# A change to a kernel

A Trainium2 kernel in raw Bass. Each change is traced through the code before it is run; then its result is given, and at the end why.

## The inputs

From the reference program:

~~~python
kernel_name = 'mk_flamingo_gated_d1_seqx_r4_0e3946'
~~~

The reference program's inputs, by name, type and shape:

~~~text
x: float32 [4, 512, 512]
ctx_2048: float32 [4, 512, 512]
g_xattn: float32 [1]
g_ffn: float32 [1]
L0_ffn_gate_w: float32 [16, 512]
L0_ffn_gate_b: float32 [16]
L0_ffn_w1: float32 [16, 352, 512]
L0_ffn_b1: float32 [16, 352]
L0_ffn_w2: float32 [16, 512, 352]
L0_ffn_b2: float32 [16, 512]
L0_ffn_w3: float32 [16, 352, 512]
L0_ffn_b3: float32 [16, 352]
L0_ffn_ws1: float32 [704, 512]
L0_ffn_bs1: float32 [704]
L0_ffn_ws2: float32 [512, 704]
L0_ffn_bs2: float32 [512]
L0_ffn_ws3: float32 [704, 512]
L0_ffn_bs3: float32 [704]
~~~

## The kernel

This version passes the check below.

~~~python
from contextlib import ExitStack
import concourse.bass as bass
from concourse import mybir
F32 = mybir.dt.float32
F32R = mybir.dt.float32r
I32 = mybir.dt.int32
ALU = mybir.AluOpType
ACT = mybir.ActivationFunctionType
AX = mybir.AxisListType
P = 128
NB = 4
BT = 512
NT = BT // P
T = NB * BT
D = 512
KC = D // P
E = 16
TOP_K = 6
H = 352
HS = 704
HID = E * H + HS
CH = -(-HID // P)
W = 3 * D + 2
UNIT = 32
UPC = P // UNIT
UNITS = CH * UPC
UE = H // UNIT
SPARE_B1 = 2.0 ** 7
BIAS_ROW = HID - (CH - 1) * P
STEPS = CH * NB
BODY = 2 * NB
EARLY = 3
LOOPS = (STEPS - EARLY) // BODY
FP8_MAX = 448.0
ACT_EPS = 1e-4
W_EPS = 1e-6
LN_EPS = 1e-5
EXP_MASK = 0x7F800000
FP8_LEAST = 2.0 ** -6
FP8_ROUND = 1.5 * 2.0 ** 20
ABSENT = -1e30
TAKEN = -3e38
T_USES = 2 * NT
SC = 4
GCH = 7 + 2 * NT
X_USES = NT + 1
def build(nc, t):
    assert H % UNIT == 0 and HS % UNIT == 0 and CH % 2 == 0
    with ExitStack() as ctx:
        def sb(name, shape, dt=F32):
            return ctx.enter_context(nc.sbuf_tensor(name + "_sb", shape, dt))
        def sem(name):
            return ctx.enter_context(nc.semaphore(name))
        xT_hi = sb("xT_hi", [P, KC, T], F32R)
        xT_lo = sb("xT_lo", [P, KC, T], F32R)
        y = sb("y", [P, T // P, D])
        ident = sb("ident", [P, P])
        gate_raw = sb("gate_raw", [P, KC, E])
        gate_hi = sb("gate_hi", [P, KC, P], F32R)
        gate_lo = sb("gate_lo", [P, KC, P], F32R)
        gate_bias = sb("gate_bias", [P, E])
        tanh_g = sb("tanh_g", [P, 2])
        const_half = sb("const_half", [P, 2, NT])
        bias_h = sb("bias_h", [P, 2, 2])
        w_raw = sb("w_raw", [P, W])
        w_hi = [sb(f"w_hi{j}", [P, 3 * D], F32R) for j in range(2)]
        w_lo = [sb(f"w_lo{j}", [P, 3 * D], F32R) for j in range(2)]
        c_bc = sb("c_bc", [P, NB, BT])
        sh = sb("silu_h32", [P, 4, BT])
        silu, h32 = sh[:, 0:2, :], sh[:, 2:4, :]
        h_hi = [sb(f"h_hi{j}", [P, BT], F32R) for j in range(2)]
        h_lo = [sb(f"h_lo{j}", [P, BT], F32R) for j in range(2)]
        ctx_v = sb("ctx_v", [P, KC * D])
        ctx_m = c_bc[:].rearrange("p b n -> p (b n)")
        ctx_hi = sb("ctx_hi", [P, KC, D], F32R)
        ctx_lo = sb("ctx_lo", [P, KC, D], F32R)
        ctx_s = sb("ctx_s", [P, 4, 16])
        xa = sb("xa", [P, NT, D])
        xm = sh
        xs = sb("xs", [P, 4, 16])
        a_hi, a_lo = h_hi, h_lo
        xb = sb("xb", [P, NT, D])
        stat = sb("stat", [P, 2, NT, 6])
        mv = sb("mv", [P, 2, NT, 2])
        rs = sb("rs", [P, 5, 2, NT])
        score = sb("score", [E, BT])
        gt = sb("gt", [P, 3, NT, E])
        biased = sb("biased", [P, 2, NT, E + 2])
        top8 = sb("top8", [P, NT, 8])
        g1 = sb("g1", [P, 3, NT])
        cw = sb("cw", [P, NT, E + 1])
        cwT = sb("cwT", [E + 1, BT])
        cexp = nc.dram_tensor("cexp", [UNITS, T], F32).ap()
        bank = [ctx.enter_context(nc.psum_tensor(f"bank{i}", [P, 512], F32)) for i in range(8)]
        psA, psB, psY = bank[0:2], bank[2:4], bank[4:6]
        psT = bank[6], bank[7], bank[1], bank[3]
        psX = bank[4:6]
        def expert_banks(first):
            return (psT, psX) if first else (psT[0:2] + tuple(psX), psT[0:2])
        S = {}
        for n in ("gates_in", "x_in", "ctx_in", "set_up", "tanh_done", "gate_hi_done", "gate_lo_done",
                  "cmax", "call", "cscale", "cv", "cm", "cq", "cdq", "chi", "clo",
                  "st1", "st2", "aggr", "powd", "rstd", "xn1", "xn2", "amax", "xsc", "xv", "xmg", "xq", "xdq",
                  "tp1", "tp2", "t_hi1", "t_hi2", "psT_free", "xmm", "psX_free", "gmm", "gtp", "gch", "gexp", "cwd",
                  "gsub", "cwtp", "cwt_free", "cstored",
                  "w_in", "w_hi_done", "w_lo_done", "a_ready", "b_ready", "silu_done",
                  "sc_done", "h_done", "hi_done", "lo_done", "y_ready", "y_free", "stored"):
            S[n] = sem(n)
        SEED, SEEDED = 1, ("tp1", "tp2", "xmm", "gtp", "cwt_free", "psT_free", "psX_free")
        c_in = [sem(f"c_in{b}") for b in range(NB)]
        block = ctx.enter_context(nc.Block())
        def val(k, o, per=1, extra=0):
            return k * (BODY * per) + (o * per + extra)
        @block.sync
        def _(sp):
            sp.sem_inc(S["cstored"], 16 * SEED)
            sp.dma_start(ctx_v[:].rearrange("p (c n) -> p c n", c=KC),
                         t["ctxT"][0].rearrange("(c p) n -> p c n", p=P)).then_inc(S["ctx_in"], 16)
            sp.dma_start(y[:, 0:NT, :], t["x"][0:BT].rearrange("(n p) d -> p n d", p=P)).then_inc(S["x_in"], 16)
            sp.dma_start(ident[:], t["ident"]).then_inc(S["gates_in"], 16)
            sp.dma_start(gate_raw[:], t["gate_wT"].rearrange("(c p) e -> p c e", p=P)).then_inc(S["gates_in"], 16)
            sp.dma_start(tanh_g[:, 0:1], t["g_xattn"].partition_broadcast(P)).then_inc(S["gates_in"], 16)
            sp.dma_start(tanh_g[:, 1:2], t["g_ffn"].partition_broadcast(P)).then_inc(S["gates_in"], 16)
            sp.dma_start(gate_bias[:], t["gate_b"].partition_broadcast(P)).then_inc(S["gates_in"], 16)
            sp.dma_start(w_raw[:], t["w_all"][0]).then_inc(S["w_in"], 16)
            x_t = t["x"].rearrange("(b n p) d -> b p n d", p=P, n=NT)
            ctx_t = t["ctxT"].rearrange("b (c p) n -> b p c n", p=P)
            ctx_dst = ctx_v[:].rearrange("p (c n) -> p c n", c=KC)
            def spread_c(b):
                sp.wait_ge(S["cwt_free"], SEED + b + 1)
                cols = bass.ds(b * BT, BT)
                sp.dma_start(cexp[0:E * UE, cols].rearrange("(e u) n -> e u n", u=UE),
                             cwT[0:E, :].unsqueeze(1).broadcast_to([E, UE, BT])).then_inc(S["cstored"], 16)
                sp.dma_start(cexp[E * UE:UNITS, cols].rearrange("(e u) n -> e u n", e=1),
                             cwT[E:E + 1, :].unsqueeze(1).broadcast_to([1, UNITS - E * UE, BT])
                             ).then_inc(S["cstored"], 16)
            for b in range(1, NB):
                sp.wait_ge(S["x_in"], 16 * b)
                sp.dma_start(y[:, b * NT:(b + 1) * NT, :], x_t[b]).then_inc(S["x_in"], 16)
            def load_ctx(b):
                sp.wait_ge(S["clo"], b)
                sp.dma_start(ctx_dst, ctx_t[bass.ds(b, 1)].squeeze(0)).then_inc(S["ctx_in"], 16)
            load_ctx(1)
            with sp.Fori(2, NB) as b:
                load_ctx(b)
                spread_c(b - 2)
            spread_c(NB - 2)
            def load_c(g, b):
                src = cexp[bass.ds(g * UPC, UPC), b * BT:(b + 1) * BT]
                sp.dma_start(c_bc[:, b, :], src.unsqueeze(1).broadcast_to([UPC, UNIT, BT])
                             ).then_inc(c_in[b], 16)
            sp.wait_ge(S["w_lo_done"], 1)
            sp.dma_start(w_raw[:], t["w_all"][1]).then_inc(S["w_in"], 16)
            sp.wait_ge(S["cstored"], 16 * SEED + 32 * (NB - 1))
            sp.wait_ge(S["cq"], 4 * NB)
            for b in range(NB - 1):
                load_c(0, b)
            spread_c(NB - 1)
            sp.wait_ge(S["cstored"], 16 * SEED + 32 * NB)
            load_c(0, NB - 1)
            def step(k, o):
                b, g = o % NB, k * 2 + o // NB
                sp.wait_ge(S["sc_done"], val(k, o, 1, 1))
                load_c(g + 1, b)
                if b == 2:
                    sp.wait_ge(S["w_lo_done"], g + 2)
                    sp.dma_start(w_raw[:], t["w_all"][bass.ds(g + 2, 1)].squeeze(0)).then_inc(S["w_in"], 16)
            step(0, 0)
            step(0, 1)
            with sp.Fori(0, LOOPS) as k:
                for o in range(2, BODY + 2):
                    step(k, o)
            for o in range(BODY * LOOPS + 2, STEPS - NB):
                sp.wait_ge(S["sc_done"], o + 1)
                load_c(o // NB + 1, o % NB)
            for b in range(NB):
                sp.wait_ge(c_in[b], 16 * CH)
                own = cexp[0:E * UE, b * BT:(b + 1) * BT].rearrange("(e u) n -> e u n", u=UE)[:, 0, :]
                sp.dma_start(c_bc[BIAS_ROW:BIAS_ROW + E, b, :], own).then_inc(c_in[b], 16)
            out_t = t["out"].rearrange("(b n p) d -> b p n d", p=P, n=NT)
            for b in range(NB - 1):
                sp.wait_ge(S["y_free"], 2 + NT * (STEPS - NB + b + 1))
                sp.dma_start(out_t[b], y[:, b * NT:(b + 1) * NT, :]).then_inc(S["stored"], 16)
            for i in range(NT):
                sp.wait_ge(S["y_free"], 2 + NT * (STEPS - 1) + i + 1)
                sp.dma_start(out_t[NB - 1][:, i, :], y[:, (NB - 1) * NT + i, :]).then_inc(S["stored"], 16)
            sp.wait_ge(S["stored"], 16 * (NB - 1 + NT))
        def wait_apart(e, name, value):
            register = e.to_reg(value)
            e.wait_ge(S["set_up"], 5)
            e.wait_ge(S[name], register)
        def half(v, h):
            n = KC * D // 2
            return v[:, h * n:(h + 1) * n]
        xa16 = xa[:].rearrange("p i (c n) -> p (i c) n", n=P)
        def prep(e, name, b, n, per):
            e.wait_ge(S[name], b * per + n + (SEED if name in SEEDED else 0))
        def rounds(e, round_):
            round_(0, True, False, True)
            with e.Fori(1, NB - 1) as r:
                round_(r, True, True, True)
            round_(NB - 1, True, True, False)
            round_(NB, False, True, False)
        @block.gpsimd
        def _(pool):
            pool.memset(const_half[:], -0.5).then_inc(S["set_up"], 1)
            pool.memset(biased[:], ABSENT).then_inc(S["set_up"], 1)
            pool.memset(gate_hi[:].bitcast(F32), 0.0).then_inc(S["set_up"], 1)
            pool.memset(gate_lo[:].bitcast(F32), 0.0).then_inc(S["set_up"], 1)
            pool.memset(mv[:], 1.0).then_inc(S["set_up"], 1)
            pool.wait_ge(S["set_up"], 5)
            def power(r):
                wait_apart(pool, "aggr", r + 1)
                pool.tensor_scalar(rs[:, 0], mv[:, :, :, 1], LN_EPS, None, ALU.add).then_inc(S["powd"], 1)
                prep(pool, "powd", r, 1, 2)
                pool.tensor_tensor(rs[:, 1], rs[:, 0], const_half[:], ALU.pow).then_inc(S["powd"], 1)
            def split_lo(g, j):
                pool.wait_ge(S["w_hi_done"], 2 * g + 2)
                pool.tensor_tensor(w_lo[j][:], w_raw[:, 0:3 * D], w_hi[j][:].bitcast(F32), ALU.subtract
                                   ).then_inc(S["w_lo_done"], 1)
            def grid_x(r, i):
                prep(pool, "xmg", r, 3 + i // 2, 4)
                for k, op in ((0, ALU.add), (2, ALU.subtract)):
                    for j in (i, i + 1):
                        if k:
                            prep(pool, "xq", r, 2 * i + j - i + 1, 2 * NT)
                        pool.tensor_tensor(xa[:, j, :], xa[:, j, :], xm[:, j, :], op).then_inc(S["xq"], 1)
            def grid_ctx(r, h):
                v, m = half(ctx_v, h), half(ctx_m, h)
                prep(pool, "cm", r, 3 + h, 4)
                pool.tensor_tensor(v, v, m, ALU.add).then_inc(S["cq"], 1)
                prep(pool, "cq", r, 2 * h + 1, 4)
                pool.tensor_tensor(v, v, m, ALU.subtract).then_inc(S["cq"], 1)
            def step(k, o, last=False):
                b, j = o % NB, o % 2
                pool.wait_ge(S["silu_done"], val(k, o, 1, 1))
                pool.wait_ge(c_in[b], (k * 2 + o // NB + 1 + (1 if last else 0)) * 16)
                pool.tensor_tensor(silu[:, j, :], silu[:, j, :], c_bc[:, b, :], ALU.mult).then_inc(S["sc_done"], 1)
                if b == 2 and not last:
                    split_lo(k * 2 + o // NB + 1, (o // NB + 1) % 2)
            def scale_x(r):
                prep(pool, "xsc", r, SC, SC)
                pool.tensor_tensor(xa16, xa16, xs[:, 2, :].unsqueeze(2).broadcast_to([P, 16, P]), ALU.mult
                                   ).then_inc(S["xv"], 1)
            def round_(r, first, second, after):
                if first:
                    wait_apart(pool, "cmax", r + 1)
                    pool.partition_all_reduce(ctx_s[:, 1, :], ctx_s[:, 0, :], P, bass.bass_isa.ReduceOp.max
                                              ).then_inc(S["call"], 1)
                if not second:
                    power(r)
                if not first:
                    split_lo(0, 0)
                if first:
                    if second:
                        scale_x(r)
                    grid_ctx(r, 0)
                if second:
                    power(r + 1)
                if first:
                    grid_ctx(r, 1)
                    grid_x(r, 0)
                if not second:
                    power(r + 1)
                if first:
                    grid_x(r, 2)
                else:
                    for o in range(EARLY):
                        step(0, o)
            rounds(pool, round_)
            with pool.Fori(0, LOOPS) as k:
                for o in range(EARLY, BODY + EARLY):
                    step(k, o)
            for o in range(BODY * LOOPS + EARLY, STEPS):
                step(0, o, last=o >= STEPS - NB)
        @block.scalar
        def _(act):
            def copy(out, in_):
                return nc.scalar.activation(out, in_, ACT.Copy)
            def split_hi(j):
                copy(bias_h[:, j, :], w_raw[:, 3 * D:W]).then_inc(S["w_hi_done"], 1)
                copy(w_hi[j][:], w_raw[:, 0:3 * D]).then_inc(S["w_hi_done"], 1)
            def blockwise(x, scale, q):
                for c in q:
                    v = x[:, c * P:(c + 1) * P]
                    last = nc.scalar.activation(v, v, ACT.Copy, scale=scale[:, c:c + 1])
                return last
            xa_flat = xa[:].rearrange("p i d -> p (i d)")
            def normalise(dst, n, half, i):
                nc.scalar.activation(dst[:, i, :], y[:, bass.ds(n * NT + i, 1), :].squeeze(1), ACT.Identity,
                                     bias=rs[:, 4, half, i:i + 1], scale=rs[:, 3, half, i:i + 1]
                                     ).then_inc(S["xn2" if half else "xn1"], 1)
            def silu_(k, o):
                act.wait_ge(S["a_ready"], val(k, o, 1, 1))
                if o > 1:
                    act.wait_ge(S["h_done"], val(k, o, 1, -1))
                nc.scalar.activation(silu[:, o % 2, :], psA[o % 2][:], ACT.Silu, bias=bias_h[:, (o // NB) % 2, 0:1]
                                     ).then_inc(S["silu_done"], 1)
            def split_next(k, o):
                g = k * 2 + o // NB
                act.wait_ge(S["w_in"], g * 16 + 32)
                if o > 1:
                    act.wait_ge(S["y_ready"], g * (NB * NT))
                split_hi((o // NB + 1) % 2)
            def hidden_hi(k, o):
                act.wait_ge(S["h_done"], val(k, o, 1, 1))
                if o > 1:
                    act.wait_ge(S["y_ready"], val(k, o, NT, -NT))
                copy(h_hi[o % 2][:], h32[:, o % 2, :]).then_inc(S["hi_done"], 1)
            def round_(r, first, second, after):
                b = r - 1
                psE, psG = expert_banks(first)
                def attention_hi(b, i):
                    prep(act, "tp1", b, i + 1, NT)
                    act.wait_ge(S["xmm"], SEED + b * NT + max(i - 1, 0))
                    copy(a_hi[i % 2][:], psT[i][:]).then_inc(S["t_hi1"], 1)
                def scale_ctx(h):
                    if h == 0:
                        prep(act, "cscale", r, SC, SC)
                    blockwise(ctx_v, ctx_s[:, 2, :], range(8 * h, 8 * h + 8)).then_inc(S["cv"], 1)
                def unscale_ctx(h):
                    prep(act, "cq", r, 2 * h + 2, 4)
                    blockwise(ctx_v, ctx_s[:, 3, :], range(8 * h, 8 * h + 8)).then_inc(S["cdq"], 1)
                if second:
                    attention_hi(b, 2)
                if first:
                    if not second:
                        scale_ctx(0)
                        scale_ctx(1)
                    prep(act, "rstd", r, 5, 5)
                    act.wait_ge(S["tp1"], SEED + r * NT)
                    for i in range(NT):
                        normalise(xa, r, 0, i)
                    if second:
                        scale_ctx(0)
                        attention_hi(b, 3)
                        scale_ctx(1)
                else:
                    attention_hi(b, 3)
                    silu_(0, 0)
                if not second:
                    act.wait_ge(S["gates_in"], 16 * 5)
                    nc.scalar.activation(tanh_g[:], tanh_g[:], ACT.Tanh).then_inc(S["tanh_done"], 1)
                    act.wait_ge(S["set_up"], 5)
                    copy(gate_hi[:, :, 0:E], gate_raw[:]).then_inc(S["gate_hi_done"], 1)
                    act.wait_ge(S["w_in"], 16)
                    split_hi(0)
                if first:
                    unscale_ctx(0)
                if second:
                    prep(act, "rstd", r + 1, 5, 5)
                    act.wait_ge(S["tp2"], SEED + b * NT)
                    for i in range(NT):
                        normalise(xb, b, 1, i)
                    for i in range(NT):
                        prep(act, "tp2", b, i + 1, NT)
                        copy(xT_hi[:, :, bass.ds(b * BT + i * P, P)],
                             psE[i][:].rearrange("p (c n) -> p c n", c=KC)).then_inc(S["t_hi2"], 1)
                if not first:
                    act.wait_ge(S["xmm"], SEED + NB * NT)
                    hidden_hi(0, 0)
                    silu_(0, 1)
                    hidden_hi(0, 1)
                if first:
                    unscale_ctx(1)
                    prep(act, "cdq", r, 2, 2)
                    act.wait_ge(S["xmm"], SEED + r * NT)
                    copy(ctx_hi[:].rearrange("p c n -> p (c n)"), ctx_v[:]).then_inc(S["chi"], 1)
                def unscale_x(i):
                    prep(act, "xq", r, 4 * (i // 2) + 3 + i % 2, 2 * NT)
                    blockwise(xa_flat, xs[:, 3, :], range(i * KC, (i + 1) * KC)).then_inc(S["xdq"], 1)
                if first:
                    unscale_x(0)
                    unscale_x(1)
                if second:
                    prep(act, "gmm", b, 1, 1)
                    act.wait_ge(S["gtp"], SEED + b)
                    copy(score[:], psG[0][0:E, :]).then_inc(S["psX_free"], 1)
                if first:
                    attention_hi(r, 0)
                    attention_hi(r, 1)
                if second:
                    prep(act, "gsub", b, 1, 1)
                    nc.scalar.activation(gt[:, 1], gt[:, 0], ACT.Exp).then_inc(S["gexp"], 1)
                if first:
                    unscale_x(2)
                    unscale_x(3)
                else:
                    split_next(0, 1)
                    silu_(0, 2)
                if second:
                    prep(act, "cwtp", b, 1, 1)
                    act.wait_ge(S["cstored"], 16 * SEED + b * 32)
                    copy(cwT[:], psT[0][0:E + 1, :]).then_inc(S["cwt_free"], 1)
            rounds(act, round_)
            def step(k, o, last=False):
                silu_(k, o)
                if o % NB == 1 and not last:
                    split_next(k, o)
                hidden_hi(k, o)
            hidden_hi(0, EARLY - 1)
            with act.Fori(0, LOOPS) as k:
                for o in range(EARLY, BODY + EARLY):
                    step(k, o)
            for o in range(BODY * LOOPS + EARLY, STEPS):
                step(0, o, last=o >= STEPS - NB)
        @block.vector
        def _(dve):
            V = nc.vector
            for n in SEEDED:
                dve.sem_inc(S[n], SEED)
            dve.wait_ge(S["set_up"], 5)
            def scales(s, name, b):
                prep(dve, name, b, 1, SC)
                V.reciprocal(s[:, 2, :], s[:, 1, :]).then_inc(S[name], 1)
                V.tensor_scalar(s[:, 3, :], s[:, 1, :], 1.0 / FP8_MAX, None, ALU.mult).then_inc(S[name], 1)
                prep(dve, name, b, 2, SC)
                V.tensor_scalar(s[:, 2, :], s[:, 2, :], FP8_MAX, None, ALU.mult).then_inc(S[name], 1)
                prep(dve, name, b, SC, SC)
            def magic(v, m, name, b):
                for h in range(2):
                    V.tensor_scalar(half(m, h).bitcast(I32), half(v, h).bitcast(I32), EXP_MASK, None,
                                    ALU.bitwise_and).then_inc(S[name], 1)
                for h in range(2):
                    prep(dve, name, b, 1 + h, 4)
                    V.tensor_scalar(half(m, h), half(m, h), FP8_LEAST, FP8_ROUND, ALU.max, ALU.mult
                                    ).then_inc(S[name], 1)
            xa_flat = xa[:].rearrange("p i d -> p (i d)")
            xm_flat = xm[:].rearrange("p i d -> p (i d)")
            cv16 = ctx_v[:].rearrange("p (q n) -> p q n", n=P)
            def row(n, i):
                return y[:, bass.ds(n * NT + i, 1), :].squeeze(1)
            def x_statistics(n):
                dve.wait_ge(S["x_in"], (n + 1) * 16)
                for i in range(NT):
                    V.bn_stats(stat[:, 0, i, :], row(n, i)).then_inc(S["st1"], 1)
            def aggregate(r, first, second):
                for half, n in ((0, r), (1, r - 2)):
                    for i in range(NT if (second if half else first) else 0):
                        wait_apart(dve, "st2" if half else "st1", n * NT + i + 1)
                        last = V.bn_aggr(mv[:, half, i, :], stat[:, half, i, :])
                last.then_inc(S["aggr"], 1)
            def deviation(r):
                prep(dve, "powd", r, 2, 2)
                V.tensor_tensor(rs[:, 2], rs[:, 1], rs[:, 1], ALU.mult).then_inc(S["rstd"], 1)
                prep(dve, "rstd", r, 1, 5)
                V.tensor_tensor(rs[:, 2], rs[:, 2], rs[:, 0], ALU.mult).then_inc(S["rstd"], 1)
                prep(dve, "rstd", r, 2, 5)
                V.tensor_scalar(rs[:, 2], rs[:, 2], -0.5, 1.5, ALU.mult, ALU.add).then_inc(S["rstd"], 1)
                prep(dve, "rstd", r, 3, 5)
                V.tensor_tensor(rs[:, 3], rs[:, 1], rs[:, 2], ALU.mult).then_inc(S["rstd"], 1)
                prep(dve, "rstd", r, 4, 5)
                V.scalar_tensor_tensor(rs[:, 4], mv[:, :, :, 0], -1.0, rs[:, 3], ALU.mult, ALU.mult
                                       ).then_inc(S["rstd"], 1)
            def add_out(k, o, i):
                dve.wait_ge(S["y_ready"], val(k, o, NT, -NT + i + 1))
                q = ((o - 1) % NB) * NT + i
                V.tensor_tensor(y[:, q, :], psY[i % 2][:], y[:, q, :], ALU.add).then_inc(S["y_free"], 1)
            def hidden(k, o):
                j = o % 2
                dve.wait_ge(S["b_ready"], val(k, o, 1, 1))
                dve.wait_ge(S["sc_done"], val(k, o, 1, 1))
                if o > 1:
                    dve.wait_ge(S["lo_done"], val(k, o, 1, -1))
                V.scalar_tensor_tensor(h32[:, j, :], psB[j][:], bias_h[:, (o // NB) % 2, 1:2],
                                       silu[:, j, :], ALU.add, ALU.mult).then_inc(S["h_done"], 1)
            def hidden_lo(k, o):
                j = o % 2
                dve.wait_ge(S["hi_done"], val(k, o, 1, 1))
                V.tensor_tensor(h_lo[j][:], h32[:, j, :], h_hi[j][:].bitcast(F32), ALU.subtract
                                ).then_inc(S["lo_done"], 1)
            def round_(r, first, second, after):
                b = r - 1
                psE, psG = expert_banks(first)
                def attention_lo(b, i):
                    prep(dve, "t_hi1", b, i + 1, NT)
                    dve.wait_ge(S["xmm"], SEED + b * NT + max(i - 1, 0))
                    V.tensor_tensor(a_lo[i % 2][:], psT[i][:],
                                    a_hi[i % 2][:].bitcast(F32), ALU.subtract
                                    ).then_inc(S["psT_free"], 1)
                def residual(i):
                    prep(dve, "xmm", b, i + 1, NT)
                    V.scalar_tensor_tensor(row(b, i), psX[i % 2][:], tanh_g[:, 0:1], row(b, i), ALU.mult, ALU.add
                                           ).then_inc(S["psX_free"], 1)
                def ctx_maxima():
                    dve.wait_ge(S["ctx_in"], (r + 1) * 16)
                    V.tensor_reduce(ctx_s[:, 0, :], cv16, AX.X, ALU.max, apply_absolute_value=True
                                    ).then_inc(S["cmax"], 1)
                def ctx_scales():
                    prep(dve, "call", r, 1, 1)
                    V.tensor_scalar(ctx_s[:, 1, :], ctx_s[:, 1, :], W_EPS, None, ALU.max).then_inc(S["cscale"], 1)
                    scales(ctx_s, "cscale", r)
                def ctx_magic():
                    prep(dve, "cv", r, 2, 2)
                    magic(ctx_v, ctx_m, "cm", r)
                def x_scales():
                    prep(dve, "xn1", r, NT, NT)
                    V.tensor_reduce(xs[:, 0, :], xa16, AX.X, ALU.max, apply_absolute_value=True
                                    ).then_inc(S["amax"], 1)
                    prep(dve, "amax", r, 1, 1)
                    V.tensor_scalar(xs[:, 1, :], xs[:, 0, :], ACT_EPS, None, ALU.max).then_inc(S["xsc"], 1)
                    scales(xs, "xsc", r)
                def scale_x():
                    V.tensor_tensor(xa16, xa16, xs[:, 2, :].unsqueeze(2).broadcast_to([P, 16, P]), ALU.mult
                                    ).then_inc(S["xv"], 1)
                def x_magic():
                    prep(dve, "xv", r, 1, 1)
                    magic(xa_flat, xm_flat, "xmg", r)
                def expert_lo(i):
                    prep(dve, "t_hi2", b, i + 1, NT)
                    cols = bass.ds(b * BT + i * P, P)
                    V.tensor_tensor(xT_lo[:, :, cols], psE[i][:].rearrange("p (c n) -> p c n", c=KC),
                                    xT_hi[:, :, cols].bitcast(F32), ALU.subtract).then_inc(S["psT_free"], 1)
                def ctx_lo_():
                    prep(dve, "chi", r, 1, 1)
                    V.tensor_tensor(ctx_lo[:].rearrange("p c n -> p (c n)"), ctx_v[:],
                                    ctx_hi[:].rearrange("p c n -> p (c n)").bitcast(F32), ALU.subtract
                                    ).then_inc(S["clo"], 1)
                if not second:
                    ctx_maxima()
                    ctx_scales()
                    x_statistics(0)
                    aggregate(0, True, False)
                    deviation(0)
                    ctx_magic()
                    x_scales()
                    scale_x()
                    x_magic()
                    x_statistics(1)
                    aggregate(1, True, False)
                    dve.wait_ge(S["gate_hi_done"], 1)
                    V.tensor_tensor(gate_lo[:, :, 0:E], gate_raw[:], gate_hi[:, :, 0:E].bitcast(F32), ALU.subtract
                                    ).then_inc(S["gate_lo_done"], 1)
                    dve.wait_ge(S["tanh_done"], 1)
                    V.tensor_copy(cw[:, :, E:E + 1], tanh_g[:, 1:2].unsqueeze(1).broadcast_to([P, NT, 1])
                                  ).then_inc(S["gate_lo_done"], 1)
                    ctx_lo_()
                    attention_lo(0, 0)
                    attention_lo(0, 1)
                    deviation(1)
                    return
                if first:
                    ctx_maxima()
                attention_lo(b, 2)
                if first:
                    ctx_scales()
                residual(0)
                if first:
                    x_scales()
                attention_lo(b, 3)
                residual(1)
                if after:
                    x_statistics(r + 1)
                if first:
                    ctx_magic()
                residual(2)
                residual(3)
                for i in range(NT):
                    wait_apart(dve, "psX_free", SEED + b * X_USES + i + 1)
                    V.bn_stats(stat[:, 1, i, :], row(b, i)).then_inc(S["st2"], 1)
                aggregate(r + 1, after, second)
                if first:
                    x_magic()
                deviation(r + 1)
                if first:
                    pass
                else:
                    hidden(0, 0)
                for i in range(NT):
                    expert_lo(i)
                if first:
                    ctx_lo_()
                else:
                    dve.nop().then_inc(S["y_free"], 2)
                    hidden_lo(0, 0)
                    hidden(0, 1)
                    hidden_lo(0, 1)
                    add_out(0, 1, 0)
                    add_out(0, 1, 1)
                def meanwhile():
                    for i in range(2):
                        if first:
                            attention_lo(r, i)
                        else:
                            add_out(0, 1, 2 + i)
                routing(b, psG[1], meanwhile)
            def routing(b, bank, meanwhile):
                prep(dve, "gtp", b, 1, 1)
                ps = bank[:, 0:NT * E].rearrange("p (i e) -> p i e", e=E)
                V.tensor_reduce(g1[:, 0, :], ps, AX.X, ALU.max).then_inc(S["gch"], 1)
                prep(dve, "gch", b, 1, GCH)
                V.tensor_tensor(gt[:, 0], ps, g1[:, 0, :].unsqueeze(2).broadcast_to([P, NT, E]), ALU.subtract
                                ).then_inc(S["gsub"], 1)
                meanwhile()
                prep(dve, "gexp", b, 1, 1)
                V.tensor_reduce(g1[:, 1, :], gt[:, 1], AX.X, ALU.add).then_inc(S["gch"], 1)
                prep(dve, "gch", b, 2, GCH)
                V.reciprocal(g1[:, 2, :], g1[:, 1, :]).then_inc(S["gch"], 1)
                prep(dve, "gch", b, 3, GCH)
                V.tensor_tensor(gt[:, 2], gt[:, 1], g1[:, 2, :].unsqueeze(2).broadcast_to([P, NT, E]), ALU.mult
                                ).then_inc(S["gch"], 1)
                prep(dve, "gch", b, 4, GCH)
                V.tensor_tensor(biased[:, 0, :, 0:E], gt[:, 2], gate_bias[:].unsqueeze(1).broadcast_to([P, NT, E]),
                                ALU.add).then_inc(S["gch"], 1)
                wait_apart(dve, "gch", b * GCH + 5)
                for i in range(NT):
                    V.max(top8[:, i, :], biased[:, 0, i, 0:E]).then_inc(S["gch"], 1)
                prep(dve, "gch", b, 5 + NT, GCH)
                V.memset(top8[:, :, TOP_K:8], ABSENT).then_inc(S["gch"], 1)
                wait_apart(dve, "gch", b * GCH + 6 + NT)
                for i in range(NT):
                    V.match_replace(biased[:, 1, i, :], top8[:, i, :], biased[:, 0, i, :], TAKEN
                                    ).then_inc(S["gch"], 1)
                prep(dve, "gch", b, 6 + 2 * NT, GCH)
                V.scalar_tensor_tensor(gt[:, 0], biased[:, 1, :, 0:E], TAKEN, gt[:, 2], ALU.is_equal, ALU.mult
                                       ).then_inc(S["gch"], 1)
                prep(dve, "gch", b, 7 + 2 * NT, GCH)
                dve.wait_ge(S["cwt_free"], SEED + b)
                V.tensor_scalar(cw[:, :, 0:E], gt[:, 0], tanh_g[:, 1:2], None, ALU.mult).then_inc(S["cwd"], 1)
            rounds(dve, round_)
            def step(k, o):
                add_out(k, o, 0)
                add_out(k, o, 1)
                hidden(k, o)
                add_out(k, o, 2)
                hidden_lo(k, o)
                add_out(k, o, 3)
            step(0, EARLY - 1)
            with dve.Fori(0, LOOPS) as k:
                for o in range(EARLY, BODY + EARLY):
                    step(k, o)
            for o in range(BODY * LOOPS + EARLY, STEPS):
                step(0, o)
            for i in range(NT):
                add_out(0, STEPS, i)
        @block.tensor
        def _(pe):
            def three(out, a_hi, a_lo, b_hi, b_lo, start, stop):
                nc.tensor.matmul(out, a_hi, b_hi, start=start, stop=False)
                nc.tensor.matmul(out, a_hi, b_lo, start=False, stop=False)
                return nc.tensor.matmul(out, a_lo, b_hi, start=False, stop=stop)
            pe.wait_ge(S["gates_in"], 16 * 5)
            def up(k, o, which):
                j, w, b = o % 2, (o // NB) % 2, o % NB
                out = (psA, psB)[which][j]
                if o > 1:
                    pe.wait_ge(S["h_done" if which else "silu_done"], val(k, o, 1, -1))
                for c in range(KC):
                    cols = slice(which * D + c * P, which * D + (c + 1) * P)
                    tok = slice(b * BT, (b + 1) * BT)
                    last = three(out[:], w_hi[w][:, cols], w_lo[w][:, cols], xT_hi[:, c, tok], xT_lo[:, c, tok],
                                 c == 0, c == KC - 1)
                last.then_inc(S["b_ready" if which else "a_ready"], 1)
            def down(k, o, i):
                j, w = (o - 1) % 2, ((o - 1) // NB) % 2
                pe.wait_ge(S["y_free"], val(k, o, NT, -NT + i + 1))
                tok = slice(i * P, (i + 1) * P)
                last = three(psY[i % 2][:], h_hi[j][:, tok], h_lo[j][:, tok], w_hi[w][:, 2 * D:3 * D],
                             w_lo[w][:, 2 * D:3 * D], True, True)
                return last
            def round_(r, first, second, after):
                b = r - 1
                psE, psG = expert_banks(first)
                def transposes(bank, i, src, signal):
                    for c in range(KC):
                        last = nc.tensor.transpose(bank[:, c * P:(c + 1) * P],
                                                   src[:, i, c * P:(c + 1) * P], ident[:])
                    last.then_inc(S[signal], 1)
                def attention_T(i):
                    pe.wait_ge(S["psT_free"], SEED + r * T_USES)
                    prep(pe, "xdq", r, i + 1, NT)
                    transposes(psT[i], i, xa, "tp1")
                def attend(b, i):
                    prep(pe, "psT_free", b, i + 1, T_USES)
                    prep(pe, "clo", b, 1, 1)
                    pe.wait_ge(S["psX_free"], SEED + b * X_USES + max(i - 1, 0))
                    for c in range(KC):
                        cols = slice(c * P, (c + 1) * P)
                        last = three(psX[i % 2][:], a_hi[i % 2][:, cols], a_lo[i % 2][:, cols], ctx_hi[:, c, :],
                                     ctx_lo[:, c, :], c == 0, c == KC - 1)
                    last.then_inc(S["xmm"], 1)
                if second:
                    for i in range(1, NT):
                        attend(b, i)
                    if not first:
                        pe.wait_ge(S["w_lo_done"], 1)
                        up(0, 0, 0)
                        up(0, 0, 1)
                        up(0, 1, 0)
                    pe.wait_ge(S["psX_free"], SEED + b * X_USES + NT)
                    for i in range(NT):
                        prep(pe, "xn2", b, i + 1, NT)
                        if i == 0:
                            pe.wait_ge(S["cwt_free"], SEED + b)
                        transposes(psE[i], i, xb, "tp2")
                    if not first:
                        up(0, 1, 1)
                    pe.wait_ge(S["psT_free"], SEED + b * T_USES + 2 * NT)
                    cols = bass.ds(b * BT, BT)
                    for c in range(KC):
                        last = three(psG[0][:], gate_hi[:, c, :], gate_lo[:, c, :], xT_hi[:, c, cols],
                                     xT_lo[:, c, cols], c == 0, c == KC - 1)
                    last.then_inc(S["gmm"], 1)
                if first:
                    attention_T(0)
                    attention_T(1)
                else:
                    pe.wait_ge(S["lo_done"], 1)
                    down(0, 1, 0).then_inc(S["y_ready"], 1)
                    down(0, 1, 1).then_inc(S["y_ready"], 1)
                if second:
                    wait_apart(pe, "psX_free", SEED + b * X_USES + NT + 1)
                    for i in range(NT):
                        last = nc.tensor.transpose(psG[1][:, i * E:(i + 1) * E], score[:, i * P:(i + 1) * P],
                                                   ident[0:E, 0:E])
                    last.then_inc(S["gtp"], 1)
                if first:
                    if not second:
                        pe.wait_ge(S["gate_lo_done"], 2)
                    attend(r, 0)
                    attention_T(2)
                    attention_T(3)
                else:
                    down(0, 1, 2).then_inc(S["y_ready"], 1)
                    down(0, 1, 3).then_inc(S["y_ready"], 1)
                    up(0, 2, 0)
                    pe.wait_ge(S["lo_done"], 2)
                    down(0, 2, 0).then_inc(S["y_ready"], 1)
                    down(0, 2, 1).then_inc(S["y_ready"], 1)
                    up(0, 2, 1)
                if second:
                    prep(pe, "cwd", b, 1, 1)
                    for i in range(NT):
                        last = nc.tensor.transpose(psT[0][0:E + 1, i * P:(i + 1) * P], cw[:, i, :], ident[:])
                    last.then_inc(S["cwtp"], 1)
            rounds(pe, round_)
            def step(k, o):
                if o % NB == 0:
                    pe.wait_ge(S["w_lo_done"], k * 2 + o // NB + 1)
                up(k, o, 0)
                if o > 0:
                    pe.wait_ge(S["lo_done"], val(k, o))
                    down(k, o, 0).then_inc(S["y_ready"], 1)
                    down(k, o, 1).then_inc(S["y_ready"], 1)
                up(k, o, 1)
                if o > 0:
                    down(k, o, 2).then_inc(S["y_ready"], 1)
                    down(k, o, 3).then_inc(S["y_ready"], 1)
            down(0, 2, 2).then_inc(S["y_ready"], 1)
            down(0, 2, 3).then_inc(S["y_ready"], 1)
            with pe.Fori(0, LOOPS) as k:
                for o in range(EARLY, BODY + EARLY):
                    step(k, o)
            for o in range(BODY * LOOPS + EARLY, STEPS):
                step(0, o)
            pe.wait_ge(S["lo_done"], STEPS)
            for i in range(NT):
                down(0, STEPS, i).then_inc(S["y_ready"], 1)
_OUT = (NB, BT, D)
def kernel(x, ctx_2048, g_xattn, g_ffn, L0_ffn_gate_w, L0_ffn_gate_b, L0_ffn_w1, L0_ffn_b1, L0_ffn_w2, L0_ffn_b2,
           L0_ffn_w3, L0_ffn_b3, L0_ffn_ws1, L0_ffn_bs1, L0_ffn_ws2, L0_ffn_bs2, L0_ffn_ws3, L0_ffn_bs3):
    import numpy as np
    import concourse.bacc as bacc
    from concourse.bass_utils import run_bass_kernel_spmd
    def rows(experts, shared, spare=0.0):
        a = np.concatenate([np.asarray(experts).reshape(E * H, -1), np.asarray(shared).reshape(HS, -1)])
        return np.concatenate([a, np.full((CH * P - HID, a.shape[1]), spare, a.dtype)])
    def up(w):
        return w.reshape(CH, P, KC, P).transpose(0, 3, 2, 1).reshape(CH, P, D)
    w1, w3 = rows(L0_ffn_w1, L0_ffn_ws1), rows(L0_ffn_w3, L0_ffn_ws3)
    w2 = rows(np.asarray(L0_ffn_w2).transpose(0, 2, 1), np.asarray(L0_ffn_ws2).T).reshape(CH, P, D)
    w2[CH - 1, BIAS_ROW:BIAS_ROW + E] = L0_ffn_b2
    w2[CH - 1, BIAS_ROW + E] = L0_ffn_bs2
    b1 = rows(L0_ffn_b1, L0_ffn_bs1, SPARE_B1).reshape(CH, P, 1)
    b3 = rows(L0_ffn_b3, L0_ffn_bs3, 1.0 / SPARE_B1).reshape(CH, P, 1)
    arrays = {
        "x": np.ascontiguousarray(np.asarray(x).reshape(T, D)),
        "ctxT": np.ascontiguousarray(np.asarray(ctx_2048).transpose(0, 2, 1)),
        "g_xattn": np.ascontiguousarray(g_xattn),
        "g_ffn": np.ascontiguousarray(g_ffn),
        "gate_wT": np.ascontiguousarray(np.asarray(L0_ffn_gate_w).T),
        "gate_b": np.ascontiguousarray(L0_ffn_gate_b),
        "w_all": np.ascontiguousarray(np.concatenate([up(w1), up(w3), w2, b1, b3], axis=2)),
        "ident": np.eye(P, dtype=np.float32),
    }
    nc = bacc.Bacc("TRN2", target_bir_lowering=False, num_devices=1)
    t = {n: nc.dram_tensor(n, a.shape, mybir.dt.from_np(a.dtype), kind="ExternalInput").ap()
         for n, a in arrays.items()}
    t["out"] = nc.dram_tensor("out", (T, D), F32, kind="ExternalOutput").ap()
    build(nc, t)
    r = run_bass_kernel_spmd(nc, [arrays], core_ids=[0])
    return r.results[0]["out"].reshape(_OUT)
~~~

## The check

Each version is built for the chip and then run in the instruction-level simulator with its race detector on. The run must end, and the outputs must be finite and agree with the reference within bounds. A version can fail by a data race, a semaphore race, a deadlock, NaN or inf, wrong values, a read of memory that it has not written, or a refusal by the build. The simulator fills memory that was never written with NaN and refuses most reads of bytes that still belong to an earlier tile.

## Change 1, to the kernel above

~~~diff
--- before.py
+++ after.py
@@ -82,7 +82,7 @@
         xb = sb("xb", [P, NT, D])
         stat = sb("stat", [P, 2, NT, 6])
         mv = sb("mv", [P, 2, NT, 2])
-        rs = sb("rs", [P, 5, 2, NT])
+        rs = sb("rs", [P, 4, 2, NT])
         score = sb("score", [E, BT])
         gt = sb("gt", [P, 3, NT, E])
         biased = sb("biased", [P, 2, NT, E + 2])
@@ -286,10 +286,6 @@
                     last = nc.scalar.activation(v, v, ACT.Copy, scale=scale[:, c:c + 1])
                 return last
             xa_flat = xa[:].rearrange("p i d -> p (i d)")
-            def normalise(dst, n, half, i):
-                nc.scalar.activation(dst[:, i, :], y[:, bass.ds(n * NT + i, 1), :].squeeze(1), ACT.Identity,
-                                     bias=rs[:, 4, half, i:i + 1], scale=rs[:, 3, half, i:i + 1]
-                                     ).then_inc(S["xn2" if half else "xn1"], 1)
             def silu_(k, o):
                 act.wait_ge(S["a_ready"], val(k, o, 1, 1))
                 if o > 1:
@@ -327,10 +323,6 @@
                     if not second:
                         scale_ctx(0)
                         scale_ctx(1)
-                    prep(act, "rstd", r, 5, 5)
-                    act.wait_ge(S["tp1"], SEED + r * NT)
-                    for i in range(NT):
-                        normalise(xa, r, 0, i)
                     if second:
                         scale_ctx(0)
                         attention_hi(b, 3)
@@ -348,10 +340,6 @@
                 if first:
                     unscale_ctx(0)
                 if second:
-                    prep(act, "rstd", r + 1, 5, 5)
-                    act.wait_ge(S["tp2"], SEED + b * NT)
-                    for i in range(NT):
-                        normalise(xb, b, 1, i)
                     for i in range(NT):
                         prep(act, "tp2", b, i + 1, NT)
                         copy(xT_hi[:, :, bass.ds(b * BT + i * P, P)],
@@ -371,18 +359,18 @@
                     blockwise(xa_flat, xs[:, 3, :], range(i * KC, (i + 1) * KC)).then_inc(S["xdq"], 1)
                 if first:
                     unscale_x(0)
-                    unscale_x(1)
                 if second:
                     prep(act, "gmm", b, 1, 1)
                     act.wait_ge(S["gtp"], SEED + b)
                     copy(score[:], psG[0][0:E, :]).then_inc(S["psX_free"], 1)
                 if first:
                     attention_hi(r, 0)
-                    attention_hi(r, 1)
+                    unscale_x(1)
                 if second:
                     prep(act, "gsub", b, 1, 1)
                     nc.scalar.activation(gt[:, 1], gt[:, 0], ACT.Exp).then_inc(S["gexp"], 1)
                 if first:
+                    attention_hi(r, 1)
                     unscale_x(2)
                     unscale_x(3)
                 else:
@@ -443,15 +431,15 @@
             def deviation(r):
                 prep(dve, "powd", r, 2, 2)
                 V.tensor_tensor(rs[:, 2], rs[:, 1], rs[:, 1], ALU.mult).then_inc(S["rstd"], 1)
-                prep(dve, "rstd", r, 1, 5)
+                prep(dve, "rstd", r, 1, 4)
                 V.tensor_tensor(rs[:, 2], rs[:, 2], rs[:, 0], ALU.mult).then_inc(S["rstd"], 1)
-                prep(dve, "rstd", r, 2, 5)
+                prep(dve, "rstd", r, 2, 4)
                 V.tensor_scalar(rs[:, 2], rs[:, 2], -0.5, 1.5, ALU.mult, ALU.add).then_inc(S["rstd"], 1)
-                prep(dve, "rstd", r, 3, 5)
+                prep(dve, "rstd", r, 3, 4)
                 V.tensor_tensor(rs[:, 3], rs[:, 1], rs[:, 2], ALU.mult).then_inc(S["rstd"], 1)
-                prep(dve, "rstd", r, 4, 5)
-                V.scalar_tensor_tensor(rs[:, 4], mv[:, :, :, 0], -1.0, rs[:, 3], ALU.mult, ALU.mult
-                                       ).then_inc(S["rstd"], 1)
+            def normalise(dst, n, half, i):
+                V.tensor_scalar(dst[:, i, :], row(n, i), mv[:, half, i, 0:1], rs[:, 3, half, i:i + 1],
+                                ALU.subtract, ALU.mult).then_inc(S["xn2" if half else "xn1"], 1)
             def add_out(k, o, i):
                 dve.wait_ge(S["y_ready"], val(k, o, NT, -NT + i + 1))
                 q = ((o - 1) % NB) * NT + i
@@ -493,6 +481,11 @@
                 def ctx_magic():
                     prep(dve, "cv", r, 2, 2)
                     magic(ctx_v, ctx_m, "cm", r)
+                def normalise_x():
+                    prep(dve, "rstd", r, 4, 4)
+                    dve.wait_ge(S["tp1"], SEED + r * NT)
+                    for i in range(NT):
+                        normalise(xa, r, 0, i)
                 def x_scales():
                     prep(dve, "xn1", r, NT, NT)
                     V.tensor_reduce(xs[:, 0, :], xa16, AX.X, ALU.max, apply_absolute_value=True
@@ -522,6 +515,7 @@
                     x_statistics(0)
                     aggregate(0, True, False)
                     deviation(0)
+                    normalise_x()
                     ctx_magic()
                     x_scales()
                     scale_x()
@@ -543,6 +537,7 @@
                     ctx_maxima()
                 attention_lo(b, 2)
                 if first:
+                    normalise_x()
                     ctx_scales()
                 residual(0)
                 if first:
@@ -562,8 +557,10 @@
                 if first:
                     x_magic()
                 deviation(r + 1)
-                if first:
-                    pass
+                prep(dve, "rstd", r + 1, 4, 4)
+                dve.wait_ge(S["tp2"], SEED + b * NT)
+                for i in range(NT):
+                    normalise(xb, b, 1, i)
                 else:
                     hidden(0, 0)
                 for i in range(NT):
@@ -703,7 +700,6 @@
                     last.then_inc(S["gmm"], 1)
                 if first:
                     attention_T(0)
-                    attention_T(1)
                 else:
                     pe.wait_ge(S["lo_done"], 1)
                     down(0, 1, 0).then_inc(S["y_ready"], 1)
@@ -717,6 +713,7 @@
                 if first:
                     if not second:
                         pe.wait_ge(S["gate_lo_done"], 2)
+                    attention_T(1)
                     attend(r, 0)
                     attention_T(2)
                     attention_T(3)
~~~

### Trace

1. The hunks, in order.
- `rs` shrinks from `[P, 5, 2, NT]` to `[P, 4, 2, NT]`.
- ACT loses `normalise`, plus its two call sites with their `rstd`, `tp1` and `tp2` waits.
- ACT order: `unscale_x(1)` now follows `attention_hi(r, 0)`, and `attention_hi(r, 1)` follows the `Exp`.
- DVE `deviation` counts `rstd` by 4 and no longer writes `rs[:, 4]`. A DVE `normalise` uses `tensor_scalar` with `mv` and `rs[:, 3]`, incrementing `xn1` or `xn2`.
- DVE gains `normalise_x()`, called in round 0 after `deviation(0)` and later after `attention_lo(b, 2)`.
- After `deviation(r + 1)`, the lines `if first: pass` are replaced by two waits and a `for` over `normalise(xb, b, 1, i)`. The old `else: hidden(0, 0)` stays.
- PE `attention_T(1)` moves after the score transposes and the `gate_lo_done` wait, just before `attend(r, 0)`.

2. `rs` and `rstd`. Does any line still use index 4 or period 5? The readers of `rs[:, 4]` were the deleted ACT activations. `deviation` now increments four times, and its waits are r*4+1, +2, +3. `normalise_x` waits r*4+4 and the xb block waits (r+1)*4+4. For r = 0, `rstd` reaches 4 and the wait asks 4. For r = 1 the xb block asks 8+... that is (1+1)*4+4 = 12, after `deviation(0)`, `deviation(1)` and `deviation(2)` have given 12. The counts agree.

3. Is the new instruction legal? `V.tensor_scalar(dst[:, i, :], row(n, i), mv[...0:1], rs[...i:i + 1], ALU.subtract, ALU.mult)` has one SBUF tensor and two `[P, 1]` scalars. The Trainium skill (page on DVE scalar operands) requires two pointer scalars to share a dtype; both are F32. All operands start at partition 0. The value (x - mean) * rstd equals the former scale and bias form.

4. Are `mv` and `rs[:, 3]` complete before they are read on the same engine? The VectorE page says a same-engine read after write needs a semaphore. `mv` comes from `bn_aggr`, whose last instruction increments `aggr`; Pool waits for it, increments `powd`, and `deviation` waits on that. `rs[:, 3]` is covered by the `rstd` wait. For the overwrite, `aggregate(1, ...)` in round 0 comes after `x_scales`, which waits `xn1` for 4 increments. Closed by `prep(dve, "xn1", r, NT, NT)`.

5. Round 0 walk. DVE `normalise_x`: `rstd` >= 4, `tp1` >= 1 (the seed), so `xn1` reaches 4. `ctx_magic` waits `cv` >= 2; ACT issues `scale_ctx(0)` and `scale_ctx(1)` after `cscale` >= 4, already produced. `x_scales`, `scale_x` and `x_magic` follow. Pool's `grid_x` raises `xq` and ACT's `unscale_x(0)` gives `xdq` 1. PE `attention_T(0)` raises `tp1` to 2. ACT `attention_hi(0, 0)` waits `tp1` >= 2 and `xmm` >= 1, then `unscale_x(1)` gives `xdq` 2.

6. Does moving `attention_T(1)` close a cycle in round 0? PE waits `gate_lo_done` >= 2, which DVE gives after `gate_hi_done` and `tanh_done`, both issued earlier on ACT. Then `attention_T(1)` needs `xdq` >= 2 and `tp1` becomes 3. ACT `attention_hi(0, 1)` waits 1+2 = 3 and proceeds. DVE `attention_lo(0, 0)` raises `psT_free` to 2, which `attend(0, 0)` needs together with `clo` >= 1 from `ctx_lo_()`. `unscale_x(2)` and `unscale_x(3)` then feed `attention_T(2)` and `attention_T(3)`. No cycle; `tp1` ends at 5.

7. Round 1 (first trip of the Fori), b = 0, `first` and `second` True. `ctx_maxima` needs `ctx_in` >= 32. `attention_lo(0, 2)` waits `t_hi1` >= 3, fed by ACT `attention_hi(0, 2)`. `normalise_x` waits `rstd` >= 8 (given by `deviation(1)`) and `tp1` >= 5, reached in step 6, so PE has finished with `xa`. `ctx_scales` needs `call` >= 2 from Pool. `residual(0)` waits `xmm` >= 2 from `attend(0, 0)`. `attention_lo(0, 3)` waits `t_hi1` >= 4; ACT runs `scale_ctx(0)` after `cscale` >= 8 and then `attention_hi(0, 3)` with `xmm` >= 3. PE `attend(0, 2)` needs `psX_free` >= 2, given by `residual(0)`. All of this advances. `aggregate(2, True, True)`, `x_magic` and `deviation(2)` follow, the last after Pool's `power(2)`.

8. The xb block. `dve.wait_ge(S["tp2"], SEED + b * NT)` asks 1 and the seed meets it. Four `normalise(xb, 0, 1, i)` raise `xn2` to 4. To what does the remaining `else:` belong? It sits at the indent of `for i in range(NT):`, so Python reads `for ... else`. That is valid syntax, and the else suite runs whenever the loop ends without `break`. There is no `break`. So `hidden(0, 0)` is emitted for every round with `second` True, including the body of `e.Fori(1, NB - 1)`.

9. Can that `hidden(0, 0)` be satisfied in round 1? It waits `dve.wait_ge(S["b_ready"], val(k, o, 1, 1))`, that is `b_ready` >= 1, and also `sc_done` >= 1. `b_ready` is incremented only by `up(..., 1)`. The earliest is `up(0, 0, 1)` on PE under `if not first:` in round NB = 4. `sc_done` first comes from Pool's `step(0, 0)`, under `else` of `if first`, also in round 4. `b_ready` is not in `SEEDED`, so it is 0 in round 1.

10. Can PE run ahead to round 4? In round 1 PE transposes xb into `psE` once `xn2` arrives, raising `tp2` to 5, and ACT raises `t_hi2`. PE then meets `pe.wait_ge(S["psT_free"], SEED + b * T_USES + 2 * NT)` = 9. After four `attention_lo` calls for b = 0 the value is 5; the other four come from `expert_lo(i)`, queued on DVE behind `hidden(0, 0)`. PE cannot pass `gmm`, ACT waits for `gmm` at the score copy, and DVE waits for `b_ready`. The cycle closes on every schedule.

11. Does anything earlier race? Rewriting `xa` in round 1 is guarded by `tp1` >= 5, the first write of `xb` by DVE has no earlier reader, and `rs[:, 3]` is rewritten only after `xn1` was waited. `attention_hi(0, 1)` writes `a_hi[1]` in round 0 with no prior `attend`. `hidden` would write `h32`, which overlays `xm`, but it never passes its wait.

12. Weighing: operand legality, counts and the ACT/PE reordering close. The `for ... else` places `hidden(0, 0)` in round 1 with a wait that only round 4 can meet, certain on any timing. The forecast is a deadlock with DVE at `b_ready` >= 1 and PE at `psT_free` >= 9.

Verdict before the run: it deadlocks (chance of passing: 2 in 100).

### Result

The version deadlocked.

~~~text
DeadlockException: Deadlock detected!
simulate(): machine quiescent with 6 timeline(s) still parked — deadlock:
  Core 0: PE waits for DVE, DVE waits for PE.
  The program has branches, so an instruction said to be still to come may never run.
  Core 0: PE is stuck at I-3437 (FusedRegOps, just before kernel.py:636): psT_free (Sem133) is 5 and must be >= 9. DVE I-1155 (TensorTensor, kernel.py:466) adds 1 on each pass of its loop, and DVE is stuck in that loop at I-1381; 21 more instructions would add to it.
  Core 0: DVE is stuck at I-1381 (EventSemaphore, just before kernel.py:453): b_ready (Sem149) is 0 and must be >= 1. PE I-2544 (Matmult, kernel.py:638) would add 1, but comes 241 instructions after I-3437, where PE is stuck; 15 more instructions would add to it.
  Core 0: SP is stuck at I-3371 (FusedRegOps, just before kernel.py:142): clo (Sem115) is 1 and must be >= 2. DVE I-1424 (TensorTensor, kernel.py:509) would add 1, but comes 10 instructions after I-1381, where DVE is stuck; 1 more instruction would add to it.
  Core 0: ACT is stuck at I-690 (EventSemaphore, just before kernel.py:279): gmm (Sem136) is 0 and must be >= 1. PE I-2266 (Matmult, kernel.py:638) would add 1, but comes 19 instructions after I-3437, where PE is stuck; 2 more instructions would add to it.
  Core 0: PL is stuck at I-300 (PartitionAllReduce, kernel.py:248): cmax (Sem107) is 2 and must be >= 3. DVE I-1144 (TensorReduce, kernel.py:475) adds 1 on each pass of its loop, and DVE is stuck in that loop at I-1381; 1 more instruction would add to it.
~~~

## Trying a fix

Step 8 found the slip, and steps 9 and 10 its cycle: DVE's `b_ready` 0 against 1 is the wait of the stray `hidden(0, 0)`, and PE's `psT_free` 5 against 9 lacks the four `expert_lo` increments. The call needs its `not first` condition back.

~~~diff
--- before.py
+++ after.py
@@ -562,5 +562,5 @@
                 for i in range(NT):
                     normalise(xb, b, 1, i)
-                else:
+                if not first:
                     hidden(0, 0)
                 for i in range(NT):
~~~

Rounds 1 to 3 now go from `normalise(xb, b, 1, i)` straight to `expert_lo`, so `psT_free` reaches 9 in round 1; `hidden(0, 0)` stays in round 4, after `up(0, 0, 1)` is issued. The risk is a hidden fault in the reordered routing part. There `gsub` precedes `attention_lo(r, 1)`, `xdq` feeds `attention_T(1)`, rewrites of `mv` and `rs` follow waits on `xn1` or a chain from `xn2`, and rewrites of `xa` follow the wait on `tp1`, so passing is likely. Chance of passing: 89 in 100.

The patched version passed the check.

The pass confirms that `hidden(0, 0)` under `if not first:` lets every round finish, and that the DVE `normalise` and the moved `attention_T(1)` hold beside it; no run tested those hunks alone, and the patched version was not run on a chip. The patch cures the fault: the call is emitted only in round 4 again. It adds no wait, gives up no part of the change, and the other new hunks leave no second stray `else:`.

## Why change 1 failed

Python's rule decides the case: the suite of a `for ... else` runs whenever the loop ends without `break`. In the passing kernel the `else:` belonged to `if first:`, so `hidden(0, 0)` existed only in round 4, where PE issues `up(0, 0, 1)` before waiting on `xn2`.

The code settles the chip's case: the waits have no other source, and the Trainium skill (page on debugging hangs) counts an unsatisfiable set of semaphore waits as a hang. A chip would hang too (not run).

The trace in hindsight. The forecast of a deadlock was right. Steps 8 to 10 decided it, and they hold. Recounted, `rstd` reaches 12 for the round 1 wait on `xb`, and `tp1` ends round 0 at 5, as steps 2 and 6 say. Step 11 is thin: for the reads of `rs[:, 3]` into `xb` it names only `xn1`, while the link is `expert_lo(i)` waiting on `t_hi2`, which follows `tp2` and `xn2`.

To carry over. When an edit removes or replaces an `if` line whose `else:` stays behind, check which statement the `else:` now belongs to, and whether each wait in its suite can be met in every round that emits it.
